# A change to a kernel

A Trainium2 kernel in raw Bass. Each change is traced through the code before it is run; then its result is given, and at the end why.

## The inputs

From the reference program:

~~~python
kernel_name = 'mk_macaron_d1_jaxref_r8_1ba0fc'
_drawn_inputs = setup_inputs
def setup_inputs(seed: int=0):
    np.random.seed(seed)
    _w = jnp.asarray
    def _L0_attn_setup():
        import jax, jax.numpy as jnp
        import numpy as np
        DIM = 128
        HEADS = 16
        DIM_HEAD = 64
        INNER = HEADS * DIM_HEAD
        EPS = 1e-10
        def safe_softmax(s):
            m = jnp.max(s, axis=-1, keepdims=True)
            e = jnp.exp(s - m)
            return e / (jnp.sum(e, axis=-1, keepdims=True) + EPS)
        key = jax.random.key(seed)
        ks = jax.random.split(key, 6)
        B, N = (4, 256)
        x = jax.random.normal(ks[0], (B, N, DIM), dtype=jnp.float32)
        s_in = 1.0 / np.sqrt(DIM)
        s_inner = 1.0 / np.sqrt(INNER)
        Wq = jax.random.uniform(ks[1], (INNER, DIM), jnp.float32, -s_in, s_in)
        Wk = jax.random.uniform(ks[2], (INNER, DIM), jnp.float32, -s_in, s_in)
        Wv = jax.random.uniform(ks[3], (INNER, DIM), jnp.float32, -s_in, s_in)
        Wo = jax.random.uniform(ks[4], (DIM, INNER), jnp.float32, -s_inner, s_inner)
        bo = jax.random.uniform(ks[5], (DIM,), jnp.float32, -s_inner, s_inner)
        return {'x': x, 'Wq': Wq, 'Wk': Wk, 'Wv': Wv, 'Wo': Wo, 'bo': bo}
    _L0_attn_in = _L0_attn_setup()
    def _L0_ffn_setup():
        import jax, jax.numpy as jnp
        import numpy as np
        TOP_K = 8
        key = jax.random.key(seed)
        k0, k1, k2, k3, k4 = jax.random.split(key, 5)
        B, S, D, E, F = (4, 256, 128, 64, 96)
        scale = 0.02
        return {'hidden_states': jax.random.normal(k0, (B, S, D), dtype=jnp.float32), 'gate_w': jax.random.normal(k1, (E, D), dtype=jnp.float32) * scale, 'gate_proj': jax.random.normal(k2, (E, D, F), dtype=jnp.float32) * scale, 'up_proj': jax.random.normal(k3, (E, D, F), dtype=jnp.float32) * scale, 'down_proj': jax.random.normal(k4, (E, F, D), dtype=jnp.float32) * scale}
    _L0_ffn_in = _L0_ffn_setup()
    _d = {'L0_attn_x': _L0_attn_in['x'], 'L0_attn_Wq': _L0_attn_in['Wq'], 'L0_attn_Wk': _L0_attn_in['Wk'], 'L0_attn_Wv': _L0_attn_in['Wv'], 'L0_attn_Wo': _L0_attn_in['Wo'], 'L0_attn_bo': _L0_attn_in['bo'], 'L0_ffn_gate_w': _L0_ffn_in['gate_w'], 'L0_ffn_gate_proj': _L0_ffn_in['gate_proj'], 'L0_ffn_up_proj': _L0_ffn_in['up_proj'], 'L0_ffn_down_proj': _L0_ffn_in['down_proj']}
    _x0 = _d['L0_attn_x']
    _d['L0_attn_x'] = jax.random.normal(jax.random.fold_in(jax.random.key(seed), 1), (16, 256, 128), dtype=_x0.dtype)
    del _x0
    return _d
def setup_inputs(seed=0):
    import zlib
    import numpy as np
    out = dict(_drawn_inputs(seed))
    spreads = {}
    factors = {'L0_attn_Wq': 4.633,
     'L0_attn_Wk': 4.598,
     'L0_attn_bo': 2.804,
     'L0_ffn_gate_w': 8.0,
     'L0_ffn_gate_proj': 8.0,
     'L0_ffn_up_proj': 8.0,
     'L0_ffn_down_proj': 8.0}
    for name, (base, spread) in spreads.items():
        noise = np.random.default_rng([zlib.crc32(name.encode()), seed]).standard_normal(out[name].shape)
        drawn = base * np.exp(spread * noise) if base else spread * noise
        out[name] = jnp.asarray(drawn.astype(out[name].dtype))
    for name, factor in factors.items():
        out[name] = (out[name] * factor).astype(out[name].dtype)
    return out
~~~

## The kernel

This version passes the check below. Parts that the changes do not touch are left out, as marked.

~~~python
import concourse.bass as bass
from concourse import mybir
from contextlib import ExitStack
FP32 = mybir.dt.float32
FP32R = mybir.dt.float32r
ALU = mybir.AluOpType
ACT = mybir.ActivationFunctionType
AX = mybir.AxisListType
P = 128
D = 128
BATCH, SEQ = 16, 256
E, F, TOP_K = 64, 96, 8
HEADS, DH = 16, 64
INNER = HEADS * DH
LN_EPS, SOFTMAX_EPS = 1e-5, 1e-10
TILES = BATCH * SEQ // P
BT = 4
NB = BT * P
BLOCKS = TILES // BT
GE = 4
GROUPS = E // GE
FS = P // GE
CPG = F // FS
CHUNKS = GROUPS * CPG
GW = CPG * P
UNROLL = 2
LAG = 2
PAIR_CHUNKS = UNROLL * CHUNKS
STATS_AT, NORM_AT, TURN_AT, SPLIT_AT, LOGIT_AT, SHIFT_AT = 3, 6, 9, 11, 14, 17
EXP_AT, PROB_AT, TOP_AT, PICK_AT, WEIGHT_AT, WTURN_AT, WCOPY_AT = 19, 22, 25, 28, 31, 34, 36
PAIRS = HEADS // 2
def macaron_block(nc, x, wq, wk, wv, wo, bo, gate_w, gate_proj, up_proj, down_proj, out):
# ... lines 33 to 35 left out
    with ctx:
        def sb(name, shape, dt=FP32, scope=ctx):
            return scope.enter_context(nc.sbuf_tensor(name, shape, dt))
        def sem(name):
            return ctx.enter_context(nc.semaphore(name))
# ... lines 41 to 44 left out
        xs = sb("xs", [P, TILES + BT, D])
        spread = sb("spread", [P, GROUPS, P], FP32R)
        ident = sb("ident", [P, P])
# ... lines 48 to 50 left out
        bias_o = sb("bias_o", [P, 1])
        stats = sb("stats", [P, BT, 6])
        mean_var = sb("mean_var", [P, BT, 2])
        var_eps = sb("var_eps", [P, BT])
        rstd = sb("rstd", [P, BT])
        neg_half = sb("neg_half", [P, BT])
        spare = sb("spare", [P, 1])
        with ExitStack() as ffn_scope:
            def fb(name, shape, dt=FP32):
                return sb(name, shape, dt, ffn_scope)
# ... lines 61 to 74 left out
        with ExitStack() as attn_scope:
            def ab(name, shape, dt=FP32):
                return sb(name, shape, dt, attn_scope)
# ... lines 78 to 81 left out
            qT = ab("qT", [P, PAIRS, SEQ])
            kT = ab("kT", [P, PAIRS, SEQ])
            v_s = ab("v_s", [P, 2, INNER])
            prob = ab("prob", [P, 3, 2, SEQ])
# ... lines 86 to 89 left out
            a_yT = ab("a_yT", [P, SEQ])
# ... lines 91 to 93 left out
        bank = [ctx.enter_context(nc.psum_tensor(f"bank{i}", [P, 512], FP32)) for i in range(8)]
# ... lines 95 to 97 left out
        small_in = sem("small_in")
        rw_split = sem("rw_split")
        def feed_forward(block, ph, loads):
            def s(name):
                return sem(f"{name}{ph}")
# ... lines 103 to 115 left out
            LOADS = [(v[:, g, :], hi[:, g, :], lo[:, g, :]) for g in range(GROUPS) for v, hi, lo in loads]
# ... lines 117 to 120 left out
            def _(sp):
                if ph == 0:
                    sp.dma_start(xs[:, 0:BT, :].rearrange("p (b s) d -> p b (s d)", s=2), x_v[:, 0:2, :]).then_inc(x_in, 16)
                for n, (view, _hi, _lo) in enumerate(LOADS):
                    if n >= 3:
                        sp.wait_ge(stage_lo, n - 2)
                    sp.dma_start(act_buf[:, n % 3, 0:GW], view).then_inc(stage_in[n % 3], 16)
                if ph == 1:
                    with sp.Fori(0, BLOCKS) as i:
                        sp.wait_ge(x_added, i + 1)
                        sp.dma_start(out_v[:, bass.ds(2 * i, 2), :],
                                     xs[:, bass.ds(BT * i, BT), :].rearrange("p (b s) d -> p b (s d)", s=2)).then_inc(x_out, 16)
                    sp.wait_ge(x_out, 16 * BLOCKS)
            @block.gpsimd
            def _(pool):
                if ph == 0:
                    nc.gpsimd.memset(ident[:, :], 0.0).then_inc(consts, 1)
                    nc.gpsimd.memset(spread[:, :, :].bitcast(FP32), 0.0).then_inc(consts, 1)
                    nc.gpsimd.memset(neg_half[:, :], -0.5).then_inc(consts, 1)
                    nc.gpsimd.memset(xs[:, TILES:TILES + BT, :], 0.0).then_inc(consts, 1)
                    pool.wait_ge(consts, 4)
                    nc.gpsimd.affine_select(out=ident[:, :], in_=ident[:, :], compare_op=ALU.not_equal, fill=1.0,
                                            base=0, pattern=[[-1, P]], channel_multiplier=1).then_inc(consts, 1)
                    wide = spread[:, :, :].rearrange("p g (i k) -> p (g i) k", k=FS)
                    nc.gpsimd.affine_select(out=wide, in_=wide.bitcast(FP32), compare_op=ALU.not_equal, fill=1.0,
                                            base=0, pattern=[[-1, E], [0, FS]], channel_multiplier=1).then_inc(consts, 1)
                    pool.wait_ge(consts, 6)
                    nc.gpsimd.affine_select(out=wide, in_=wide.bitcast(FP32), compare_op=ALU.not_equal, fill=1.0,
                                            base=-E, pattern=[[-1, E], [0, FS]], channel_multiplier=1).then_inc(consts, 1)
                def rstd_of(count):
                    pool.wait_ge(var_ready, count)
                    nc.gpsimd.tensor_tensor(rstd[:, :], var_eps[:, :], neg_half[:, :], ALU.pow).then_inc(rstd_ready, 1)
                rstd_of(1)
                with pool.Fori(0, BLOCKS // UNROLL) as i:
                    for c, blk, k in positions():
                        if c < PAIR_CHUNKS and k == STATS_AT:
                            rstd_of(i * UNROLL + blk + 2)
                        if c < PAIR_CHUNKS:
                            pool.wait_ge(hi_done, i * PAIR_CHUNKS + c + 1)
                            if c >= 2:
                                pool.wait_ge(down_done, i * PAIR_CHUNKS + c - 1)
                            nc.gpsimd.tensor_tensor(h_lo[:, c % 2, :], act_buf[:, c % 3, :], h_hi[:, c % 2, :].bitcast(FP32),
                                                    ALU.subtract).then_inc(lo_done, 1)
            @block.scalar
            def _(act):
                if ph == 0:
                    act.dma_start(rw[:, :], gate_w).then_inc(small_in, 16)
                    act.dma_start(bias_o[:, :], bo).then_inc(small_in, 16)
                    act.dma_start(xs[:, BT:TILES, :].rearrange("p (b s) d -> p b (s d)", s=2), x_v[:, 2:BATCH, :]).then_inc(x_in, 16)
                for n, (_view, hi, _lo) in enumerate(LOADS):
                    act.wait_ge(stage_in[n % 3], 16 * (n // 3 + 1))
                    nc.scalar.activation(hi, act_buf[:, n % 3, 0:GW], ACT.Copy).then_inc(stage_hi, 1)
                def exp_of(count):
                    act.wait_ge(shifted, count)
# ... lines 175 to 268 left out
            def _(dve):
                if ph == 0:
                    dve.wait_ge(small_in, 32)
                    nc.vector.tensor_copy(rw_hi[:, :], rw[:, :]).then_inc(rw_split, 1)
                    dve.wait_ge(rw_split, 1)
                    nc.vector.tensor_tensor(rw_lo[:, :], rw[:, :], rw_hi[:, :].bitcast(FP32), ALU.subtract).then_inc(rw_split, 1)
                    dve.wait_ge(x_in, 32)
                    dve.wait_ge(consts, 7)
                CHAIN = 2 + 5 + 7
                def over_experts(a):
                    return a.unsqueeze(2).broadcast_to([P, BT, E])
                def stage(k, tile0, done, nth, slot):
                    def step(ins, n):
                        ins.then_inc(chain, 1)
                        dve.wait_ge(chain, done + n)
# ... lines 284 to 341 left out
                STAGES = (STATS_AT, NORM_AT, SPLIT_AT, SHIFT_AT, PROB_AT, TOP_AT, PICK_AT, WEIGHT_AT, WCOPY_AT)
                def add_y(count, tile0):
                    dve.wait_ge(y_turned, count)
                    here = xs[:, bass.ds(tile0, BT), :]
                    nc.vector.tensor_tensor(here, here, aux[:, :].rearrange("p (t d) -> p t d", d=D), ALU.add).then_inc(x_added, 1)
# ... lines 347 to 354 left out
                with dve.Fori(0, BLOCKS // UNROLL) as i:
                    for c, blk, k in positions():
                        if c < PAIR_CHUNKS:
                            at = i * PAIR_CHUNKS + c + 1
                            G = c // CPG
# ... lines 360 to 373 left out
        def attention(block):
            weights_in = sem("attn_weights_in")
            chain, var_ready, rstd_ready, xn_ready = sem("a_chain"), sem("a_var_ready"), sem("a_rstd_ready"), sem("a_xn_ready")
            xn_turned, xnT_ready, qkv_done = sem("a_xn_turned"), sem("a_xnT_ready"), sem("a_qkv_done")
            even_taken, odd_taken = sem("even_taken"), sem("odd_taken")
            scores_done, max_done, exp_done, inv_ready, scaled = (sem("scores_done"), sem("max_done"), sem("a_exp_done"),
                                                                  sem("inv_ready"), sem("a_scaled"))
            prob_turned, probT_ready, context_done, ctxT_ready = (sem("prob_turned"), sem("probT_ready"),
                                                                  sem("context_done"), sem("ctxT_ready"))
            out_done, outT_ready, out_turned, added = sem("out_done"), sem("outT_ready"), sem("out_turned"), sem("a_added")
            turn_ps = bank[4:6]
            ctx_ps, aux = bank[6], bank[7]
            UNITS = [(w, n) for n in range(PAIRS // 2) for w in "qk"] + [("v", n) for n in range(4)]
            HALF = len(UNITS) // 2
            def score_ps(h):
                return bank[h % 4]
            @block.sync
            def _(sp):
                for a, b in ((wq_s[:, :], wq), (wk_s[:, :], wk), (wv_s[:, :], wv), (wo_s[:, :, :], wo)):
                    sp.dma_start(a, b).then_inc(weights_in, 16)
            @block.gpsimd
            def _(pool):
                with pool.Fori(0, BATCH) as b:
                    pool.wait_ge(var_ready, b + 1)
                    nc.gpsimd.tensor_tensor(rstd[:, 0:2], var_eps[:, 0:2], neg_half[:, 0:2], ALU.pow).then_inc(rstd_ready, 1)
            @block.tensor
            def _(pe):
                pe.wait_ge(weights_in, 64)
                with pe.Fori(0, BATCH) as b:
                    pe.wait_ge(xn_ready, b + 1)
                    for s in range(2):
                        last = nc.tensor.transpose(aux[:, s * P:(s + 1) * P], a_rows[:, s, :], ident[:, :])
                    last.then_inc(xn_turned, 1)
                    pe.wait_ge(xnT_ready, b + 1)
                    for n, (what, w) in enumerate(UNITS):
                        if n >= 4:
                            taken = odd_taken if n % 2 else even_taken
                            pe.wait_ge(taken, b * HALF + (n - 4) // 2 + 1)
                        if what == "v":
                            s, half = w // 2, w % 2
                            last = nc.tensor.matmul(bank[n % 4][:, :], a_xnT[:, s * P:(s + 1) * P],
                                                    wv_s[:, half * 512:(half + 1) * 512], start=True, stop=True)
                        else:
                            src = wq_s if what == "q" else wk_s
                            for m in range(2):
                                p = 2 * w + m
                                last = nc.tensor.matmul(bank[n % 4][:, m * SEQ:(m + 1) * SEQ], src[:, p * P:(p + 1) * P],
                                                        a_xnT[:, :], start=True, stop=True)
                        last.then_inc(qkv_done, 1)
                    def scores(p):
                        if p >= 2:
                            pe.wait_ge(exp_done, b * HEADS + 2 * p - 2)
                        for qt in range(2):
                            for hh in range(2):
                                r = DH * hh
                                last = nc.tensor.matmul(score_ps(2 * p + hh)[:, qt * SEQ:(qt + 1) * SEQ],
                                                        qT[r:r + DH, p, qt * P:(qt + 1) * P], kT[r:r + DH, p, :],
                                                        start=True, stop=True)
                        last.then_inc(scores_done, 1)
                    def turn(h):
                        pe.wait_ge(scaled, b * HEADS + h + 1)
                        if h >= 2:
                            pe.wait_ge(probT_ready, b * HEADS + h - 1)
                        for kt in range(2):
                            for qt in range(2):
                                last = nc.tensor.transpose(turn_ps[h % 2][:, kt * SEQ + qt * P:kt * SEQ + (qt + 1) * P],
                                                           prob[:, h % 3, qt, kt * P:(kt + 1) * P], ident[:, :])
                        last.then_inc(prob_turned, 1)
                    def context(p):
                        pe.wait_ge(probT_ready, b * HEADS + 2 * p + 2)
                        if p >= 1:
                            pe.wait_ge(ctxT_ready, b * PAIRS + p)
                        for kt in range(2):
                            for hh in range(2):
                                r, h = DH * hh, 2 * p + hh
                                last = nc.tensor.matmul(ctx_ps[r:r + DH, 0:SEQ], v_s[:, kt, h * DH:(h + 1) * DH],
                                                        probT[:, h % 4, kt, :], start=(kt == 0), stop=(kt == 1))
                        last.then_inc(context_done, 1)
                    pe.wait_ge(even_taken, b * HALF + HALF)
                    pe.wait_ge(odd_taken, b * HALF + HALF)
                    scores(0)
                    scores(1)
                    for p in range(PAIRS):
                        turn(2 * p)
                        turn(2 * p + 1)
                        if p + 2 < PAIRS:
                            scores(p + 2)
                        if p >= 1:
                            context(p - 1)
                    context(PAIRS - 1)
                    pe.wait_ge(ctxT_ready, b * PAIRS + PAIRS)
                    for p in range(PAIRS):
                        last = nc.tensor.matmul(aux[:, 0:SEQ], wo_s[:, p, :], ctxT[:, p, :], start=(p == 0), stop=(p == PAIRS - 1))
                    last.then_inc(out_done, 1)
                    pe.wait_ge(outT_ready, b + 1)
                    for s in range(2):
                        last = nc.tensor.transpose(aux[:, SEQ + s * P:SEQ + (s + 1) * P], a_yT[:, s * P:(s + 1) * P], ident[:, :])
                    last.then_inc(out_turned, 1)
            def take(engine, b, n, ready):
                what, w = UNITS[n]
                engine.wait_ge(qkv_done, b * len(UNITS) + n + 1)
                if what == "v":
                    s, half = w // 2, w % 2
                    dst = v_s[:, s, half * 512:(half + 1) * 512]
                else:
                    dst = (qT if what == "q" else kT)[:, 2 * w:2 * w + 2, :].rearrange("p m q -> p (m q)")
                if n % 2:
                    nc.vector.tensor_copy(dst, bank[n % 4][:, :]).then_inc(ready, 1)
                else:
                    nc.scalar.activation(dst, bank[n % 4][:, :], ACT.Copy, scale=DH ** -0.5 if what == "q" else 1.0).then_inc(ready, 1)
            @block.scalar
            def _(act):
                with act.Fori(0, BATCH) as b:
                    for n in range(0, len(UNITS), 2):
                        take(act, b, n, even_taken)
                    def exps(h):
                        act.wait_ge(max_done, b * HEADS + h + 1)
                        if h >= 3:
                            act.wait_ge(prob_turned, b * HEADS + h - 2)
                        for qt in range(2):
                            last = nc.scalar.activation(prob[:, h % 3, qt, :], score_ps(h)[:, qt * SEQ:(qt + 1) * SEQ], ACT.Exp,
                                                        bias=neg_max[:, h, qt:qt + 1], accum_out=row_sum[:, h, qt:qt + 1])
                        last.then_inc(exp_done, 1)
                    def take_turned(h):
                        act.wait_ge(prob_turned, b * HEADS + h + 1)
                        if h >= 4:
                            act.wait_ge(context_done, b * PAIRS + (h - 4) // 2 + 1)
                        nc.scalar.activation(probT[:, h % 4, :, :].rearrange("p k q -> p (k q)"), turn_ps[h % 2][:, :],
                                             ACT.Copy).then_inc(probT_ready, 1)
                    for h in range(HEADS + 2):
                        if h < HEADS:
                            exps(h)
                        if h >= 2:
                            take_turned(h - 2)
                    act.wait_ge(out_done, b + 1)
                    nc.scalar.activation(a_yT[:, :], aux[:, 0:SEQ], ACT.Identity, bias=bias_o[:, 0:1]).then_inc(outT_ready, 1)
            @block.vector
            def _(dve):
                CHAIN = 2 + HEADS
                with dve.Fori(0, BATCH) as b:
                    def step(ins, n):
                        ins.then_inc(chain, 1)
                        dve.wait_ge(chain, b * CHAIN + n)
                    def row(s):
                        return xs[:, bass.ds(2 * b + s, 1), :].rearrange("p a d -> p (a d)")
                    for s in range(2):
                        last = nc.vector.bn_stats(stats[:, s, :], row(s))
                    step(last, 1)
                    nc.vector.memset(spare[:, :], 0.0)
                    for s in range(2):
                        last = nc.vector.bn_aggr(mean_var[:, s, :], stats[:, s, :])
                    step(last, 2)
                    nc.vector.tensor_scalar(var_eps[:, 0:2], mean_var[:, 0:2, 1], LN_EPS, None, ALU.add).then_inc(var_ready, 1)
                    dve.wait_ge(rstd_ready, b + 1)
                    for s in range(2):
                        last = nc.vector.tensor_scalar(a_rows[:, s, :], row(s), mean_var[:, s, 0:1], rstd[:, s:s + 1],
                                                       ALU.subtract, ALU.mult)
                    last.then_inc(xn_ready, 1)
                    dve.wait_ge(xn_turned, b + 1)
                    nc.vector.tensor_copy(a_xnT[:, :], aux[:, 0:SEQ]).then_inc(xnT_ready, 1)
                    for n in range(1, len(UNITS), 2):
                        take(dve, b, n, odd_taken)
                    def maxes(h):
                        if h % 2 == 0:
                            dve.wait_ge(scores_done, b * PAIRS + h // 2 + 1)
                        nc.vector.tensor_reduce(neg_max[:, h, :], score_ps(h)[:, :].rearrange("p (t k) -> p t k", k=SEQ),
                                                AX.X, ALU.max, negate=True).then_inc(max_done, 1)
                    def scale(h):
                        dve.wait_ge(exp_done, b * HEADS + h + 1)
                        step(nc.vector.tensor_scalar(row_inv[:, h, :], row_sum[:, h, :], SOFTMAX_EPS, None, ALU.add), 3 + h)
                        nc.vector.reciprocal(row_inv[:, h, :], row_inv[:, h, :]).then_inc(inv_ready, 1)
                        dve.wait_ge(inv_ready, b * HEADS + h + 1)
                        for qt in range(2):
                            last = nc.vector.tensor_scalar(prob[:, h % 3, qt, :], prob[:, h % 3, qt, :], row_inv[:, h, qt:qt + 1],
                                                           None, ALU.mult)
                        last.then_inc(scaled, 1)
                    def take_context(p):
                        dve.wait_ge(context_done, b * PAIRS + p + 1)
                        nc.vector.tensor_copy(ctxT[:, p, :], ctx_ps[:, 0:SEQ]).then_inc(ctxT_ready, 1)
                    maxes(0)
                    maxes(1)
                    for h in range(HEADS):
                        scale(h)
                        if h + 2 < HEADS:
                            maxes(h + 2)
                        if h % 2 == 1 and h >= 5:
                            take_context((h - 5) // 2)
                    for p in range(PAIRS - 2, PAIRS):
                        take_context(p)
                    dve.wait_ge(out_turned, b + 1)
                    here = xs[:, bass.ds(2 * b, 2), :]
                    nc.vector.tensor_tensor(here, here, aux[:, SEQ:2 * SEQ].rearrange("p (s d) -> p s d", d=D),
                                            ALU.add).then_inc(added, 1)
                    dve.wait_ge(added, b + 1)
        with nc.Block() as block:
# ... lines 569 to 573 left out
_SHAPE = (16, 256, 128)
def kernel(**inputs):
# ... lines 576 to 580 left out
    def columns(w):
        w = w.reshape(GROUPS, GE, D, CPG, FS).transpose(2, 0, 3, 1, 4)
        return w.reshape(D, GROUPS, GW)
    down = a["ffn_down_proj"].reshape(GROUPS, GE, CPG, FS, D).transpose(1, 3, 0, 2, 4).reshape(P, GROUPS, GW)
    laid = {
# ... lines 586 to 588 left out
        "bo": a["attn_bo"].reshape(D, 1),
# ... lines 590 to 594 left out
    for name, v in laid.items():
        arrays[f"in_{name}"] = v = _np.ascontiguousarray(v)
        args[name] = nc.dram_tensor(f"in_{name}", v.shape, _mybir.dt.from_np(v.dtype), kind="ExternalInput").ap()
    args["out"] = nc.dram_tensor("out_x", _SHAPE, _mybir.dt.float32, kind="ExternalOutput").ap()
# ... lines 599 to 602 left out
~~~

## The check

Each version is built for the chip and then run in the instruction-level simulator with its race detector on. The run must end, and the outputs must be finite and agree with the reference within bounds. A version can fail by a data race, a semaphore race, a deadlock, NaN or inf, wrong values, a read of memory that it has not written, or a refusal by the build. The simulator fills memory that was never written with NaN and refuses most reads of bytes that still belong to an earlier tile.

## Change 1, to the kernel above

~~~diff
--- before.py
+++ after.py
@@ -48,7 +48,8 @@
         rw = sb("rw", [P, E])
         rw_hi = sb("rw_hi", [P, E], FP32R)
         rw_lo = sb("rw_lo", [P, E], FP32R)
-        bias_o = sb("bias_o", [P, 1])
+        bias_row = sb("bias_row", [1, D])
+        ones_row = sb("ones_row", [1, P])
         stats = sb("stats", [P, BT, 6])
         mean_var = sb("mean_var", [P, BT, 2])
         var_eps = sb("var_eps", [P, BT])
@@ -82,12 +83,11 @@
             qT = ab("qT", [P, PAIRS, SEQ])
             kT = ab("kT", [P, PAIRS, SEQ])
             v_s = ab("v_s", [P, 2, INNER])
-            prob = ab("prob", [P, 3, 2, SEQ])
+            prob = ab("prob", [P, 8, 2, SEQ])
             probT = ab("probT", [P, 4, 2, SEQ])
             ctxT = ab("ctxT", [P, PAIRS, SEQ])
             a_rows = ab("a_rows", [P, 2, D])
             a_xnT = ab("a_xnT", [P, SEQ])
-            a_yT = ab("a_yT", [P, SEQ])
             neg_max = ab("neg_max", [P, HEADS, 2])
             row_sum = ab("row_sum", [P, HEADS, 2])
             row_inv = ab("row_inv", [P, HEADS, 2])
@@ -165,7 +165,6 @@
             def _(act):
                 if ph == 0:
                     act.dma_start(rw[:, :], gate_w).then_inc(small_in, 16)
-                    act.dma_start(bias_o[:, :], bo).then_inc(small_in, 16)
                     act.dma_start(xs[:, BT:TILES, :].rearrange("p (b s) d -> p b (s d)", s=2), x_v[:, 2:BATCH, :]).then_inc(x_in, 16)
                 for n, (_view, hi, _lo) in enumerate(LOADS):
                     act.wait_ge(stage_in[n % 3], 16 * (n // 3 + 1))
@@ -268,7 +267,7 @@
             @block.vector
             def _(dve):
                 if ph == 0:
-                    dve.wait_ge(small_in, 32)
+                    dve.wait_ge(small_in, 16)
                     nc.vector.tensor_copy(rw_hi[:, :], rw[:, :]).then_inc(rw_split, 1)
                     dve.wait_ge(rw_split, 1)
                     nc.vector.tensor_tensor(rw_lo[:, :], rw[:, :], rw_hi[:, :].bitcast(FP32), ALU.subtract).then_inc(rw_split, 1)
@@ -374,197 +373,255 @@
         def attention(block):
             weights_in = sem("attn_weights_in")
             chain, var_ready, rstd_ready, xn_ready = sem("a_chain"), sem("a_var_ready"), sem("a_rstd_ready"), sem("a_xn_ready")
-            xn_turned, xnT_ready, qkv_done = sem("a_xn_turned"), sem("a_xnT_ready"), sem("a_qkv_done")
-            even_taken, odd_taken = sem("even_taken"), sem("odd_taken")
-            scores_done, max_done, exp_done, inv_ready, scaled = (sem("scores_done"), sem("max_done"), sem("a_exp_done"),
-                                                                  sem("inv_ready"), sem("a_scaled"))
+            xn_turned, xnT_ready, unit_done = sem("a_xn_turned"), sem("a_xnT_ready"), sem("unit_done")
+            act_taken, dve_taken = sem("act_taken"), sem("dve_taken")
+            scores_done, max_done, exp_done, sum_ready, inv_ready, scaled = (
+                sem("scores_done"), sem("max_done"), sem("a_exp_done"), sem("sum_ready"), sem("inv_ready"), sem("a_scaled"))
             prob_turned, probT_ready, context_done, ctxT_ready = (sem("prob_turned"), sem("probT_ready"),
                                                                   sem("context_done"), sem("ctxT_ready"))
-            out_done, outT_ready, out_turned, added = sem("out_done"), sem("outT_ready"), sem("out_turned"), sem("a_added")
-            turn_ps = bank[4:6]
-            ctx_ps, aux = bank[6], bank[7]
-            UNITS = [(w, n) for n in range(PAIRS // 2) for w in "qk"] + [("v", n) for n in range(4)]
-            HALF = len(UNITS) // 2
+            out_done, added = sem("out_done"), sem("a_added")
+            turn_ps, unit_ps, ctx_ps, out_ps = bank[4:8]
+            UNITS = ([("qk", p) for p in range(6)] + [("v", (0, 0)), ("qk", 6), ("v", (1, 0)), ("qk", 7),
+                                                       ("v", (0, 1)), ("v", (1, 1))])
+            NU = len(UNITS)
+            AHEAD = 4
+            SCALED_AHEAD = 2
             def score_ps(h):
                 return bank[h % 4]
+            def later(b, h):
+                return (b, h) if h < HEADS else (b + 1, h - HEADS)
             @block.sync
             def _(sp):
                 for a, b in ((wq_s[:, :], wq), (wk_s[:, :], wk), (wv_s[:, :], wv), (wo_s[:, :, :], wo)):
                     sp.dma_start(a, b).then_inc(weights_in, 16)
+                sp.dma_start(bias_row[:, :], bo).then_inc(weights_in, 16)
             @block.gpsimd
             def _(pool):
+                nc.gpsimd.memset(ones_row[:, :], 1.0).then_inc(weights_in, 1)
+                def rstd_of(n):
+                    pool.wait_ge(var_ready, n + 1)
+                    nc.gpsimd.tensor_tensor(rstd[:, 0:2], var_eps[:, 0:2], neg_half[:, 0:2], ALU.pow).then_inc(rstd_ready, 1)
+                rstd_of(0)
+                rstd_of(1)
                 with pool.Fori(0, BATCH) as b:
-                    pool.wait_ge(var_ready, b + 1)
-                    nc.gpsimd.tensor_tensor(rstd[:, 0:2], var_eps[:, 0:2], neg_half[:, 0:2], ALU.pow).then_inc(rstd_ready, 1)
+                    rstd_of(b + 2)
             @block.tensor
             def _(pe):
-                pe.wait_ge(weights_in, 64)
+                def turn_xn(n, first):
+                    pe.wait_ge(xn_ready, n + 1)
+                    if not first:
+                        pe.wait_ge(act_taken, n * NU)
+                    for s in range(2):
+                        last = nc.tensor.transpose(unit_ps[:, s * P:(s + 1) * P], a_rows[:, s, :], ident[:, :])
+                    last.then_inc(xn_turned, 1)
+                def unit(n, u):
+                    what, w = UNITS[u]
+                    if u == 0:
+                        pe.wait_ge(xnT_ready, n + 1)
+                    else:
+                        pe.wait_ge(act_taken, n * NU + u)
+                        if UNITS[u - 1][0] == "qk":
+                            pe.wait_ge(dve_taken, n * PAIRS + UNITS[u - 1][1] + 1)
+                    if what == "v":
+                        s, half = w
+                        last = nc.tensor.matmul(unit_ps[:, :], a_xnT[:, s * P:(s + 1) * P],
+                                                wv_s[:, half * 512:(half + 1) * 512], start=True, stop=True)
+                    else:
+                        for m, weights in enumerate((wq_s, wk_s)):
+                            last = nc.tensor.matmul(unit_ps[:, m * SEQ:(m + 1) * SEQ], weights[:, w * P:(w + 1) * P],
+                                                    a_xnT[:, :], start=True, stop=True)
+                    last.then_inc(unit_done, 1)
+                def scores(n, p, first=False):
+                    pe.wait_ge(act_taken, n * NU + UNITS.index(("qk", p)) + 1)
+                    pe.wait_ge(dve_taken, n * PAIRS + p + 1)
+                    if not first:
+                        pe.wait_ge(exp_done, n * HEADS + 2 * p - 2)
+                    for qt in range(2):
+                        for hh in range(2):
+                            r = DH * hh
+                            last = nc.tensor.matmul(score_ps(2 * p + hh)[:, qt * SEQ:(qt + 1) * SEQ],
+                                                    qT[r:r + DH, p, qt * P:(qt + 1) * P], kT[r:r + DH, p, :],
+                                                    start=True, stop=True)
+                    last.then_inc(scores_done, 1)
+                def turn(b, h):
+                    pe.wait_ge(scaled, b * HEADS + h + 1)
+                    if h >= 1:
+                        pe.wait_ge(probT_ready, b * HEADS + h)
+                    for kt in range(2):
+                        for qt in range(2):
+                            last = nc.tensor.transpose(turn_ps[:, kt * SEQ + qt * P:kt * SEQ + (qt + 1) * P],
+                                                       prob[:, h % 8, qt, kt * P:(kt + 1) * P], ident[:, :])
+                    last.then_inc(prob_turned, 1)
+                def context(b, p):
+                    pe.wait_ge(probT_ready, b * HEADS + 2 * p + 2)
+                    if p >= 1:
+                        pe.wait_ge(ctxT_ready, b * PAIRS + p)
+                    for kt in range(2):
+                        for hh in range(2):
+                            r, h = DH * hh, 2 * p + hh
+                            last = nc.tensor.matmul(ctx_ps[r:r + DH, 0:SEQ], v_s[:, kt, h * DH:(h + 1) * DH],
+                                                    probT[:, h % 4, kt, :], start=(kt == 0), stop=(kt == 1))
+                    last.then_inc(context_done, 1)
+                def project(b, s):
+                    here = out_ps[:, s * D:(s + 1) * D]
+                    for p in range(PAIRS):
+                        nc.tensor.matmul(here, ctxT[:, p, s * P:(s + 1) * P], wo_s[:, p, :], start=(p == 0), stop=False)
+                    nc.tensor.matmul(here, ones_row[:, :], bias_row[:, :], start=False, stop=True).then_inc(out_done, 1)
+                pe.wait_ge(weights_in, 16 * 5 + 1)
+                turn_xn(0, True)
+                for u in range(NU):
+                    unit(0, u)
+                turn_xn(1, False)
+                scores(0, 0, True)
+                scores(0, 1, True)
                 with pe.Fori(0, BATCH) as b:
-                    pe.wait_ge(xn_ready, b + 1)
-                    for s in range(2):
-                        last = nc.tensor.transpose(aux[:, s * P:(s + 1) * P], a_rows[:, s, :], ident[:, :])
-                    last.then_inc(xn_turned, 1)
-                    pe.wait_ge(xnT_ready, b + 1)
-                    for n, (what, w) in enumerate(UNITS):
-                        if n >= 4:
-                            taken = odd_taken if n % 2 else even_taken
-                            pe.wait_ge(taken, b * HALF + (n - 4) // 2 + 1)
-                        if what == "v":
-                            s, half = w // 2, w % 2
-                            last = nc.tensor.matmul(bank[n % 4][:, :], a_xnT[:, s * P:(s + 1) * P],
-                                                    wv_s[:, half * 512:(half + 1) * 512], start=True, stop=True)
-                        else:
-                            src = wq_s if what == "q" else wk_s
-                            for m in range(2):
-                                p = 2 * w + m
-                                last = nc.tensor.matmul(bank[n % 4][:, m * SEQ:(m + 1) * SEQ], src[:, p * P:(p + 1) * P],
-                                                        a_xnT[:, :], start=True, stop=True)
-                        last.then_inc(qkv_done, 1)
-                    def scores(p):
-                        if p >= 2:
-                            pe.wait_ge(exp_done, b * HEADS + 2 * p - 2)
-                        for qt in range(2):
-                            for hh in range(2):
-                                r = DH * hh
-                                last = nc.tensor.matmul(score_ps(2 * p + hh)[:, qt * SEQ:(qt + 1) * SEQ],
-                                                        qT[r:r + DH, p, qt * P:(qt + 1) * P], kT[r:r + DH, p, :],
-                                                        start=True, stop=True)
-                        last.then_inc(scores_done, 1)
-                    def turn(h):
-                        pe.wait_ge(scaled, b * HEADS + h + 1)
-                        if h >= 2:
-                            pe.wait_ge(probT_ready, b * HEADS + h - 1)
-                        for kt in range(2):
-                            for qt in range(2):
-                                last = nc.tensor.transpose(turn_ps[h % 2][:, kt * SEQ + qt * P:kt * SEQ + (qt + 1) * P],
-                                                           prob[:, h % 3, qt, kt * P:(kt + 1) * P], ident[:, :])
-                        last.then_inc(prob_turned, 1)
-                    def context(p):
-                        pe.wait_ge(probT_ready, b * HEADS + 2 * p + 2)
-                        if p >= 1:
-                            pe.wait_ge(ctxT_ready, b * PAIRS + p)
-                        for kt in range(2):
-                            for hh in range(2):
-                                r, h = DH * hh, 2 * p + hh
-                                last = nc.tensor.matmul(ctx_ps[r:r + DH, 0:SEQ], v_s[:, kt, h * DH:(h + 1) * DH],
-                                                        probT[:, h % 4, kt, :], start=(kt == 0), stop=(kt == 1))
-                        last.then_inc(context_done, 1)
-                    pe.wait_ge(even_taken, b * HALF + HALF)
-                    pe.wait_ge(odd_taken, b * HALF + HALF)
-                    scores(0)
-                    scores(1)
-                    for p in range(PAIRS):
-                        turn(2 * p)
-                        turn(2 * p + 1)
-                        if p + 2 < PAIRS:
-                            scores(p + 2)
-                        if p >= 1:
-                            context(p - 1)
-                    context(PAIRS - 1)
+                    for t in range(PAIRS):
+                        turn(b, 2 * t)
+                        n, h = later(b, 2 * t + AHEAD)
+                        scores(n, h // 2)
+                        turn(b, 2 * t + 1)
+                        unit(b + 1, UNITS.index(("qk", t)))
+                        if t >= 1:
+                            context(b, t - 1)
+                        if t in (5, 6):
+                            unit(b + 1, UNITS.index(("v", (t - 5, 0))))
+                    context(b, PAIRS - 1)
+                    unit(b + 1, NU - 2)
                     pe.wait_ge(ctxT_ready, b * PAIRS + PAIRS)
-                    for p in range(PAIRS):
-                        last = nc.tensor.matmul(aux[:, 0:SEQ], wo_s[:, p, :], ctxT[:, p, :], start=(p == 0), stop=(p == PAIRS - 1))
-                    last.then_inc(out_done, 1)
-                    pe.wait_ge(outT_ready, b + 1)
-                    for s in range(2):
-                        last = nc.tensor.transpose(aux[:, SEQ + s * P:SEQ + (s + 1) * P], a_yT[:, s * P:(s + 1) * P], ident[:, :])
-                    last.then_inc(out_turned, 1)
-            def take(engine, b, n, ready):
-                what, w = UNITS[n]
-                engine.wait_ge(qkv_done, b * len(UNITS) + n + 1)
-                if what == "v":
-                    s, half = w // 2, w % 2
-                    dst = v_s[:, s, half * 512:(half + 1) * 512]
-                else:
-                    dst = (qT if what == "q" else kT)[:, 2 * w:2 * w + 2, :].rearrange("p m q -> p (m q)")
-                if n % 2:
-                    nc.vector.tensor_copy(dst, bank[n % 4][:, :]).then_inc(ready, 1)
-                else:
-                    nc.scalar.activation(dst, bank[n % 4][:, :], ACT.Copy, scale=DH ** -0.5 if what == "q" else 1.0).then_inc(ready, 1)
+                    project(b, 0)
+                    unit(b + 1, NU - 1)
+                    project(b, 1)
+                    turn_xn(b + 2, False)
+            def take_q(n, p, first):
+                nc_wait = UNITS.index(("qk", p))
+                act = nc.scalar
+                act.wait_ge(unit_done, n * NU + nc_wait + 1)
+                if not first:
+                    act.wait_ge(scores_done, n * PAIRS + p + 1 - PAIRS)
+                nc.scalar.activation(qT[:, p, :], unit_ps[:, 0:SEQ], ACT.Copy, scale=DH ** -0.5).then_inc(act_taken, 1)
             @block.scalar
             def _(act):
-                with act.Fori(0, BATCH) as b:
-                    for n in range(0, len(UNITS), 2):
-                        take(act, b, n, even_taken)
-                    def exps(h):
-                        act.wait_ge(max_done, b * HEADS + h + 1)
-                        if h >= 3:
-                            act.wait_ge(prob_turned, b * HEADS + h - 2)
-                        for qt in range(2):
-                            last = nc.scalar.activation(prob[:, h % 3, qt, :], score_ps(h)[:, qt * SEQ:(qt + 1) * SEQ], ACT.Exp,
-                                                        bias=neg_max[:, h, qt:qt + 1], accum_out=row_sum[:, h, qt:qt + 1])
-                        last.then_inc(exp_done, 1)
-                    def take_turned(h):
-                        act.wait_ge(prob_turned, b * HEADS + h + 1)
-                        if h >= 4:
-                            act.wait_ge(context_done, b * PAIRS + (h - 4) // 2 + 1)
-                        nc.scalar.activation(probT[:, h % 4, :, :].rearrange("p k q -> p (k q)"), turn_ps[h % 2][:, :],
-                                             ACT.Copy).then_inc(probT_ready, 1)
-                    for h in range(HEADS + 2):
-                        if h < HEADS:
-                            exps(h)
-                        if h >= 2:
-                            take_turned(h - 2)
-                    act.wait_ge(out_done, b + 1)
-                    nc.scalar.activation(a_yT[:, :], aux[:, 0:SEQ], ACT.Identity, bias=bias_o[:, 0:1]).then_inc(outT_ready, 1)
+                def take_v(n, u, first):
+                    s, half = UNITS[u][1]
+                    act.wait_ge(unit_done, n * NU + u + 1)
+                    if not first:
+                        act.wait_ge(context_done, n * PAIRS - PAIRS + 4 * (half + 1))
+                    nc.scalar.activation(v_s[:, s, half * 512:(half + 1) * 512], unit_ps[:, :], ACT.Copy).then_inc(act_taken, 1)
+                def exps(n, h, first=False):
+                    act.wait_ge(max_done, n * HEADS + h + 1)
+                    if not first:
+                        act.wait_ge(prob_turned, n * HEADS + h - 7)
+                    for qt in range(2):
+                        last = nc.scalar.activation(prob[:, h % 8, qt, :], score_ps(h)[:, qt * SEQ:(qt + 1) * SEQ], ACT.Exp,
+                                                    bias=neg_max[:, h, qt:qt + 1], accum_out=row_sum[:, h, qt:qt + 1])
+                    last.then_inc(exp_done, 1)
+                def take_turned(b, h):
+                    act.wait_ge(prob_turned, b * HEADS + h + 1)
+                    if h >= 4:
+                        act.wait_ge(context_done, b * PAIRS + (h - 4) // 2 + 1)
+                    nc.scalar.activation(probT[:, h % 4, :, :].rearrange("p k q -> p (k q)"), turn_ps[:, :],
+                                         ACT.Copy).then_inc(probT_ready, 1)
+                for u, (what, w) in enumerate(UNITS):
+                    if what == "v":
+                        take_v(0, u, True)
+                    else:
+                        take_q(0, w, True)
+                for h in range(AHEAD):
+                    exps(0, h, True)
+                def body(b, first):
+                    for h in range(HEADS):
+                        t = h // 2
+                        take_turned(b, h)
+                        exps(*later(b, h + AHEAD), first=first and h + AHEAD < 8)
+                        if h % 2:
+                            take_q(b + 1, t, False)
+                            if t in (5, 6):
+                                take_v(b + 1, UNITS.index(("v", (t - 5, 0))), False)
+                    take_v(b + 1, NU - 2, False)
+                    take_v(b + 1, NU - 1, False)
+                body(0, True)
+                with act.Fori(1, BATCH) as b:
+                    body(b, False)
             @block.vector
             def _(dve):
-                CHAIN = 2 + HEADS
+                CHAIN = 2
+                def row(n, s):
+                    return xs[:, bass.ds(2 * n + s, 1), :].rearrange("p a d -> p (a d)")
+                def normalise(n, part):
+                    if part == 0:
+                        for s in range(2):
+                            last = nc.vector.bn_stats(stats[:, s, :], row(n, s))
+                        last.then_inc(chain, 1)
+                        dve.wait_ge(chain, n * CHAIN + 1)
+                        nc.vector.memset(spare[:, :], 0.0)
+                        for s in range(2):
+                            last = nc.vector.bn_aggr(mean_var[:, s, :], stats[:, s, :])
+                        last.then_inc(chain, 1)
+                        dve.wait_ge(chain, n * CHAIN + 2)
+                        nc.vector.tensor_scalar(var_eps[:, 0:2], mean_var[:, 0:2, 1], LN_EPS, None, ALU.add).then_inc(var_ready, 1)
+                    else:
+                        dve.wait_ge(rstd_ready, n + 1)
+                        for s in range(2):
+                            last = nc.vector.tensor_scalar(a_rows[:, s, :], row(n, s), mean_var[:, s, 0:1], rstd[:, s:s + 1],
+                                                           ALU.subtract, ALU.mult)
+                        last.then_inc(xn_ready, 1)
+                def take_xn(n):
+                    dve.wait_ge(xn_turned, n + 1)
+                    nc.vector.tensor_copy(a_xnT[:, :], unit_ps[:, 0:SEQ]).then_inc(xnT_ready, 1)
+                def take_k(n, p, first):
+                    dve.wait_ge(unit_done, n * NU + UNITS.index(("qk", p)) + 1)
+                    if not first:
+                        dve.wait_ge(scores_done, n * PAIRS + p + 1 - PAIRS)
+                    nc.vector.tensor_copy(kT[:, p, :], unit_ps[:, SEQ:2 * SEQ]).then_inc(dve_taken, 1)
+                def maxes(n, h):
+                    dve.wait_ge(scores_done, n * PAIRS + h // 2 + 1)
+                    nc.vector.tensor_reduce(neg_max[:, h, :], score_ps(h)[:, :].rearrange("p (t k) -> p t k", k=SEQ),
+                                            AX.X, ALU.max, negate=True).then_inc(max_done, 1)
+                def scale(n, h):
+                    dve.wait_ge(exp_done, n * HEADS + h + 1)
+                    nc.vector.tensor_scalar(row_inv[:, h, :], row_sum[:, h, :], SOFTMAX_EPS, None, ALU.add).then_inc(sum_ready, 1)
+                    dve.wait_ge(sum_ready, n * HEADS + h + 1)
+                    nc.vector.reciprocal(row_inv[:, h, :], row_inv[:, h, :]).then_inc(inv_ready, 1)
+                    dve.wait_ge(inv_ready, n * HEADS + h + 1)
+                    for qt in range(2):
+                        last = nc.vector.tensor_scalar(prob[:, h % 8, qt, :], prob[:, h % 8, qt, :], row_inv[:, h, qt:qt + 1],
+                                                       None, ALU.mult)
+                    last.then_inc(scaled, 1)
+                def take_context(b, p):
+                    dve.wait_ge(context_done, b * PAIRS + p + 1)
+                    nc.vector.tensor_copy(ctxT[:, p, :], ctx_ps[:, 0:SEQ]).then_inc(ctxT_ready, 1)
+                normalise(0, 0)
+                normalise(0, 1)
+                take_xn(0)
+                for p in range(PAIRS):
+                    take_k(0, p, True)
+                normalise(1, 0)
+                normalise(1, 1)
+                take_xn(1)
+                for h in range(AHEAD):
+                    maxes(0, h)
+                for h in range(SCALED_AHEAD):
+                    scale(0, h)
                 with dve.Fori(0, BATCH) as b:
-                    def step(ins, n):
-                        ins.then_inc(chain, 1)
-                        dve.wait_ge(chain, b * CHAIN + n)
-                    def row(s):
-                        return xs[:, bass.ds(2 * b + s, 1), :].rearrange("p a d -> p (a d)")
-                    for s in range(2):
-                        last = nc.vector.bn_stats(stats[:, s, :], row(s))
-                    step(last, 1)
-                    nc.vector.memset(spare[:, :], 0.0)
-                    for s in range(2):
-                        last = nc.vector.bn_aggr(mean_var[:, s, :], stats[:, s, :])
-                    step(last, 2)
-                    nc.vector.tensor_scalar(var_eps[:, 0:2], mean_var[:, 0:2, 1], LN_EPS, None, ALU.add).then_inc(var_ready, 1)
-                    dve.wait_ge(rstd_ready, b + 1)
-                    for s in range(2):
-                        last = nc.vector.tensor_scalar(a_rows[:, s, :], row(s), mean_var[:, s, 0:1], rstd[:, s:s + 1],
-                                                       ALU.subtract, ALU.mult)
-                    last.then_inc(xn_ready, 1)
-                    dve.wait_ge(xn_turned, b + 1)
-                    nc.vector.tensor_copy(a_xnT[:, :], aux[:, 0:SEQ]).then_inc(xnT_ready, 1)
-                    for n in range(1, len(UNITS), 2):
-                        take(dve, b, n, odd_taken)
-                    def maxes(h):
-                        if h % 2 == 0:
-                            dve.wait_ge(scores_done, b * PAIRS + h // 2 + 1)
-                        nc.vector.tensor_reduce(neg_max[:, h, :], score_ps(h)[:, :].rearrange("p (t k) -> p t k", k=SEQ),
-                                                AX.X, ALU.max, negate=True).then_inc(max_done, 1)
-                    def scale(h):
-                        dve.wait_ge(exp_done, b * HEADS + h + 1)
-                        step(nc.vector.tensor_scalar(row_inv[:, h, :], row_sum[:, h, :], SOFTMAX_EPS, None, ALU.add), 3 + h)
-                        nc.vector.reciprocal(row_inv[:, h, :], row_inv[:, h, :]).then_inc(inv_ready, 1)
-                        dve.wait_ge(inv_ready, b * HEADS + h + 1)
-                        for qt in range(2):
-                            last = nc.vector.tensor_scalar(prob[:, h % 3, qt, :], prob[:, h % 3, qt, :], row_inv[:, h, qt:qt + 1],
-                                                           None, ALU.mult)
-                        last.then_inc(scaled, 1)
-                    def take_context(p):
-                        dve.wait_ge(context_done, b * PAIRS + p + 1)
-                        nc.vector.tensor_copy(ctxT[:, p, :], ctx_ps[:, 0:SEQ]).then_inc(ctxT_ready, 1)
-                    maxes(0)
-                    maxes(1)
                     for h in range(HEADS):
-                        scale(h)
-                        if h + 2 < HEADS:
-                            maxes(h + 2)
-                        if h % 2 == 1 and h >= 5:
-                            take_context((h - 5) // 2)
-                    for p in range(PAIRS - 2, PAIRS):
-                        take_context(p)
-                    dve.wait_ge(out_turned, b + 1)
+                        t = h // 2
+                        maxes(*later(b, h + AHEAD))
+                        scale(*later(b, h + SCALED_AHEAD))
+                        if h % 2:
+                            take_k(b + 1, t, False)
+                        elif t >= 2:
+                            take_context(b, t - 2)
+                        if h == 3:
+                            normalise(b + 2, 0)
+                        if h == 7:
+                            normalise(b + 2, 1)
+                    take_context(b, PAIRS - 2)
+                    take_context(b, PAIRS - 1)
+                    dve.wait_ge(out_done, 2 * b + 2)
                     here = xs[:, bass.ds(2 * b, 2), :]
-                    nc.vector.tensor_tensor(here, here, aux[:, SEQ:2 * SEQ].rearrange("p (s d) -> p s d", d=D),
+                    nc.vector.tensor_tensor(here, here, out_ps[:, 0:2 * D].rearrange("p (s d) -> p s d", d=D),
                                             ALU.add).then_inc(added, 1)
-                    dve.wait_ge(added, b + 1)
+                    take_xn(b + 2)
         with nc.Block() as block:
             feed_forward(block, 0, [(gate_proj, gate_hi, gate_lo), (up_proj, up_hi, up_lo), (down_proj, down_hi, down_lo)])
         with nc.Block() as block:
@@ -586,7 +643,7 @@
         "x": a["attn_x"],
         "wq": a["attn_Wq"].T, "wk": a["attn_Wk"].T, "wv": a["attn_Wv"].T,
         "wo": a["attn_Wo"].T.reshape(PAIRS, P, D).transpose(1, 0, 2),
-        "bo": a["attn_bo"].reshape(D, 1),
+        "bo": a["attn_bo"].reshape(1, D),
         "gate_w": a["ffn_gate_w"].T,
         "gate_proj": columns(a["ffn_gate_proj"]), "up_proj": columns(a["ffn_up_proj"]), "down_proj": down,
     }
~~~

### Trace

1. Hunks, in order.
   - SBUF: `bias_o` goes; `bias_row` [1,128] and `ones_row` [1,128] come.
   - `prob` grows from 3 to 8 slots; `a_yT` goes.
   - The scalar queue loses the bias DMA, and `small_in` is waited at 16.
   - Attention is rewritten with banks 0-3 for scores, 4 `turn_ps`, 5 `unit_ps`, 6 `ctx_ps`, 7 `out_ps`. New semaphores are `unit_done`, `act_taken`, `dve_taken` and `sum_ready`. Image b+1's projections run inside image b, and b+2 is normalised there.
   - `bo` is reshaped to (1, D).

2. Space. `prob` grows by 5*2*256*4 = 10240 bytes per partition, `a_yT` returns 1024, and the two rows add 1024. The visible attention tensors plus four 4096-byte weights come to roughly 80 KiB beside about 28 KiB of visible shared tensors. That is below 208 KiB, the tensors of the left-out lines not counted.

3. Are the constants written before use? `bias_row` is filled by the fifth sync DMA and `ones_row` by the Pool memset. PE waits `16 * 5 + 1` = 81. Five DMAs give 80 and the memset gives 1, so 81 needs every increment. The mixture on one semaphore is unusual, since the Trainium skill's DMA page advises a dedicated one that is 0 at first DMA use. The value itself cannot be met early. `small_in` now has one producer, and 16 is its total.

4. Projection algebra. `ctxT[:, p, s*P:...]` is [inner, token] as lhsT and `wo_s[:, p, :]` is [inner, D], so the output is [token, D], matching `xs`. The K=1 product of ones and bias adds bo to each token. Groups s=0 and s=1 share bank 7, but s=0 ends before s=1 starts, so clearing its bits loses no data. DVE waits `2 * b + 2`, after both.

5. Extra images. Rows reach n=17, indices 34 and 35, inside TILES+BT=36. `memset(xs[:, TILES:TILES + BT, :], 0.0)` wrote them. Variance 0 plus LN_EPS is finite, so image 16 has zero scores and exp 1. Pool runs rstd_of for 0, 1 and then 2..17, 18 in all. DVE normalises 0, 1 and 2..17, so the counts agree.

6. Prologue. PE turns image 0, and units 0..11 each wait `act_taken` u plus `dve_taken` after a qk unit. ACT takes all 12 in UNITS order and DVE takes 8. turn_xn(1) needs act_taken 12, which arrives. scores(0,0) and (0,1) follow, then maxes 0..3, exps 0..3 and scale 0,1. Nothing blocks.

7. Loop b=0, t=0. turn(0,0) needs scaled 1. scores(0,2) needs exp_done 2. turn(0,1) needs probT_ready 1, given by take_turned(0), which precedes exps(4). unit(1,0) needs xnT_ready 2, already given. At t=1, unit(1,1) needs act_taken 13 and dve_taken 9, both from the takes at h=1. context(0,0) then lets take_turned(4) pass with context_done 1. In the middle, at t=5, ACT runs take_q(1,5) and then the v(0,0) take, matching PE. At t=6 both run qk6 then v(1,0); at t=7 both run qk7. The tail is units 10 and 11 on both. No cycle appears, and b=15 has the same shape with n=16 and 17.

8. Is a `prob` slot overwritten early? exps(0,8) waits prob_turned 1, head 0. exps(1,0) waits 16-7=9, head 8 of image 0. Both are the slot's old owner. For heads 4..7, `first` correctly skips the wait.

9. Does a score bank change too soon? scores(1,0) waits exp_done 14, so heads 12 and 13 have left banks 0 and 1. Their maxima precede their exps.

10. `v_s`, `qT`, `kT`. A half-0 v take for image 1 waits context_done 4, pairs 0..3; half 1 waits 8. take_q(1,t) and take_k(1,t) wait scores_done t+1, the old reader. context(1,0) follows turn_xn(2), which waited act_taken 24, so the new v is complete.

11. `probT` for heads 0..3 has no context wait. take_turned(1,0) waits prob_turned 17, and that transpose follows context(0,7). The Trainium skill's TensorE page gives matmuls in-order start and completion, which closes it. turn(1,0) on bank 4 is covered because context(0,7) waited probT_ready 16.

12. `out_ps` reuse: project(1,0) waits ctxT_ready 16, from a DVE copy issued after the add of image 0 on a strict FIFO queue. `ctxT` reuse follows out_done. `a_xnT` is rewritten only after turn_xn, behind all its unit readers. The removed `added` wait guards no later read of those tiles inside this block.

13. Who reads bank 5, and when? unit(0,0) writes q in columns 0:256 and k in 256:512 of `unit_ps`, on all 128 partitions. `act.wait_ge(unit_done, n * NU + nc_wait + 1)` is 1, after which ACT reads `unit_ps[:, 0:SEQ]`. `dve.wait_ge(unit_done, ...)` is also 1, after which DVE reads `unit_ps[:, SEQ:2 * SEQ]`. Does anything order the two? ACT does not wait on `dve_taken` and DVE does not wait on `act_taken`. Only PE waits for both, before the next unit. In the prologue both engines are idle at that wait and start together.

14. Do disjoint columns save them? Both reads use all quadrants of one 2 KiB bank. The Trainium skill's PSUM page says that ScalarE-read with VectorE-read on the same bank and quadrant collides, at disjoint columns too, raising PSUM_COLLISION and mostly returning wrong data. The old `take` split engines by unit parity over different banks, `bank[n % 4]`, so a unit had one reader. The new split puts two readers in one bank. It recurs for every qk unit, beginning with the first.

15. Weighing. Counts, slots, shapes and the wait graph hold. The shared `weights_in` is a small doubt. The fault met first is the unordered ACT and DVE reads of bank 5 after unit(0,0). The remaining uncertainty is whether the check treats read against read as a conflict. The forecast is a PSUM bank conflict.

Verdict before the run: it fails with a data race (chance of passing: 42 in 100).

### Result

The version failed with a data race.

~~~text
PsumBankConflict: PSUM bank conflict (core 0): Activation READ(bank5) and the earlier DVE READ(bank5) both use PSUM bank 5, partitions 0-31, and nothing orders them: the earlier instruction is DVE instruction #1187 and engine Activation is only synchronized with DVE instructions through #1186.
Prior Instruction I-5227 : DVE TensorCopy wait:S[unit_done]>=1 out=[dt.float32@kT_set:[[2048, 128], [1, 256]]] in=[dt.float32@bank5_set+256:[[512, 128], [1, 256]]]  update:S[dve_taken]++1
Current Instruction I-4769 : ACT Activation wait:S[unit_done]>=1 out=[dt.float32@qT_set:[[2048, 128], [1, 256]]] in=[dt.float32@bank5_set:[[512, 128], [1, 256]], 0, 0.125, 0] func=ActivationFunctionType.Copy  update:S[act_taken]++1
~~~

## Trying a fix

Steps 13 and 14 found this fault. I-5227 is DVE's `take_k` copy, reading bank 5 from column 256; I-4769 is ACT's `take_q`, reading from column 0. Both wait only for `unit_done` at 1, and ACT is synchronized with DVE only through #1186, not copy #1187. `take_k` needs the matching `act_taken` wait.

~~~diff
--- before.py
+++ after.py
@@ -571,4 +571,5 @@
                 def take_k(n, p, first):
                     dve.wait_ge(unit_done, n * NU + UNITS.index(("qk", p)) + 1)
+                    dve.wait_ge(act_taken, n * NU + UNITS.index(("qk", p)) + 1)
                     if not first:
                         dve.wait_ge(scores_done, n * PAIRS + p + 1 - PAIRS)
~~~

ACT increments `act_taken` once per unit, so index plus 1 names the q read of the same unit, in the prologue and the loop. ACT reaches `take_q` using only maxima and scales that DVE issued earlier, and PE writes bank 5 again only after `dve_taken`, so no cycle shows. The risk is a fault hidden behind this early one: the last add is no longer awaited, and the pipelined body has never run. Chance of passing: 80 in 100.

The patched version passed the check.

The run confirms that the added wait closes the conflict on bank 5 and that the pipelined body completes; no chip ran it. It cures the fault: one order between the two reads was needed, and only their overlap is given up. A `dve_taken` wait in `take_q` would be another place. The forecast's "using only maxima and scales" is false. `take_turned` also depends on earlier `take_context` copies, in image 0 for heads from 6 on, through `context_done` and `ctxT_ready`. The units that `take_q` reads also follow earlier `take_xn` and `take_k` copies. DVE issues all of these before the `take_k` in question, so its conclusion that there is no cycle stands.

## Why change 1 failed

The rule that decides the case is in the Trainium skill's PSUM page: ScalarE and VectorE may not read one bank and quadrant unordered, even at disjoint columns. Before the change each unit had a single reader on `bank[n % 4]`. On a chip, reads that overlap would raise PSUM_COLLISION and mostly return wrong data.

The trace in hindsight. The forecast of a failure was right. Step 13 decided it, by finding two readers on the same `unit_done` value, and step 14 supplied the bank rule.

Step 2's "roughly 80 KiB" recounts to 76160 bytes, about 74 KiB; the whole still stays below 208 KiB. Step 6 gives unit 0 an `act_taken` wait, but with `u == 0` it waits only `xnT_ready`, which changes no conclusion. Step 5 takes the padding tiles as still zero after the feed-forward phase, which rests partly on the left-out `stage` lines.

The first result settles step 15's doubt: the checker does treat read against read as a conflict. The patched version keeps DMA and memset increments together on `weights_in` and passes, so the check accepts the mixture that step 3 found unusual. It also passes without the removed `added` wait that step 12 discusses.

To carry over. When a change splits the evacuation of one PSUM bank between ScalarE and VectorE within the same 32-partition quadrant, check that a wait orders the two reads, since disjoint columns and a shared producer semaphore do not.
